# A change to a kernel

A Trainium2 kernel in Tile. Each change is traced through the code before it is run; then its result is given, and at the end why.

## The inputs

From the reference program:

~~~python
kernel_name = 'mk_conv_seq_d2_conv_nhwc256_111516'
def setup_inputs(seed: int = 0):
    np.random.seed(seed)
    _w = jnp.asarray
    def _rec_inputs():
        import jax
        import jax.numpy as jnp
        _gk = jax.random.key(seed)
        x = -0.0005207 + 1.001 * jax.random.normal(jax.random.fold_in(_gk, 1), (8, 32, 32, 256), jnp.float32)
        return x
    x = _rec_inputs()
    def _L0_conv_setup():
        import jax, jax.numpy as jnp
        import numpy as np
        N_CHANNELS = 256
        N_HEADS = 4
        key = jax.random.key(seed)
        k_x, k_qkv, k_out, k_b = jax.random.split(key, 4)
        C, h = (N_CHANNELS, N_HEADS)
        x = jax.random.normal(k_x, (8, 32, 32, C), dtype=jnp.float32)
        W_qkv = jax.random.normal(k_qkv, (C, h * C * 3), dtype=jnp.float32) * C ** (-0.5)
        W_out = jax.random.normal(k_out, (h * C, C), dtype=jnp.float32) * (h * C) ** (-0.5)
        b_out = jnp.zeros((C,), dtype=jnp.float32)
        return {'x': x, 'W_qkv': W_qkv, 'W_out': W_out, 'b_out': b_out}
    _L0_conv_all = _L0_conv_setup()
    _L0_conv_in = {k: v for k, v in _L0_conv_all.items() if k in ('W_qkv', 'W_out', 'b_out', )}
    del _L0_conv_all
    def _L1_conv_setup():
        import jax, jax.numpy as jnp
        import numpy as np
        key = jax.random.key(seed)
        ks = jax.random.split(key, 8)
        B, H, W, C = (4, 64, 64, 256)
        Ck = C // 8
        x = jax.random.normal(ks[0], (B, H, W, C), dtype=jnp.float32)
        Wf = jax.random.normal(ks[1], (C, Ck), dtype=jnp.float32) * (1.0 / np.sqrt(C))
        Wg = jax.random.normal(ks[2], (C, Ck), dtype=jnp.float32) * (1.0 / np.sqrt(C))
        Wh = jax.random.normal(ks[3], (C, C), dtype=jnp.float32) * (1.0 / np.sqrt(C))
        bf = jnp.zeros((Ck,), dtype=jnp.float32)
        bg = jnp.zeros((Ck,), dtype=jnp.float32)
        bh = jnp.zeros((C,), dtype=jnp.float32)
        gamma = jax.random.normal(ks[4], (), dtype=jnp.float32) * 0.1
        return {'x': x, 'Wf': Wf, 'bf': bf, 'Wg': Wg, 'bg': bg, 'Wh': Wh, 'bh': bh, 'gamma': gamma}
    _L1_conv_all = _L1_conv_setup()
    _L1_conv_in = {k: v for k, v in _L1_conv_all.items() if k in ('Wf', 'bf', 'Wg', 'bg', 'Wh', 'bh', 'gamma', )}
    del _L1_conv_all
    return {
        "x": x,
        "L0_conv_W_qkv": _L0_conv_in["W_qkv"],
        "L0_conv_W_out": _L0_conv_in["W_out"],
        "L0_conv_b_out": _L0_conv_in["b_out"],
        "L1_conv_Wf": _L1_conv_in["Wf"],
        "L1_conv_bf": _L1_conv_in["bf"],
        "L1_conv_Wg": _L1_conv_in["Wg"],
        "L1_conv_bg": _L1_conv_in["bg"],
        "L1_conv_Wh": _L1_conv_in["Wh"],
        "L1_conv_bh": _L1_conv_in["bh"],
        "L1_conv_gamma": _L1_conv_in["gamma"],
    }
~~~

## The kernel

This version passes the check below. Parts that the changes do not touch are left out, as marked.

~~~python
from contextlib import ExitStack
from functools import partial
import concourse.bass as bass
import concourse.tile as tile
from concourse import mybir
from concourse.bass import ts
from concourse import bass_isa
from concourse._compat import with_exitstack
F32 = mybir.dt.float32
AF = mybir.ActivationFunctionType
ALU = mybir.AluOpType
AX = mybir.AxisListType
PSUM = bass.MemoryType.PSUM
P = 128
@with_exitstack
def kernel_body(
    ctx: ExitStack,
    tc: tile.TileContext,
    x: bass.AP,
    w_qkv: bass.AP,
    w_out: bass.AP,
    b_out: bass.AP,
# ... lines 23 to 30 left out
):
    nc = tc.nc
    B, H, W, C = x.shape
    N = H * W
    HEADS = w_qkv.shape[1] // (3 * C)
    CK = w_f.shape[1]
    CC = C // P
    NT = N // P
    NB = 512
    NBLK = N // NB
    HT = NB // P
    HB = NB // 2
    HN = N // 2
    CV = C + 4
    SCALE = C ** (-0.5)
    SUM_LOW, SUM_HIGH = N / 8.0, N * 8.0
    x_v = x.rearrange("b h w c -> b (h w) c").rearrange("b (k p t) c -> b p k (t c)", p=P, t=HT)
    out_v = out.rearrange("b h w c -> b (h w) c").rearrange("b (k p t) c -> b p k (t c)", p=P, t=HT)
    const = ctx.enter_context(tc.tile_pool(name="const", bufs=1))
    pools = {}
    def open_pools(stack, name, sizes):
        made = {}
        for tag, bufs in sizes.items():
            psum = tag.startswith("ps")
            key = (tag if psum else "sb", bufs)
            if key not in made:
                more = dict(space=PSUM) if psum else {}
                made[key] = stack.enter_context(
                    tc.tile_pool(name=f"{name}_{key[0]}{bufs}", bufs=bufs, **more)
                )
            pools[tag] = made[key]
    def tile_of(tag, shape, name):
        return pools[tag].tile(shape, F32, tag=tag, name=name)
    rows, rows1 = {}, {}
    def load_x(b, parts=1):
        t = tile_of("rows", [P, NT, C], f"x_{b}")
        n = HT // parts
        for k in range(NBLK):
            for i in range(parts):
                nc.sync.dma_start(
                    t[:, k * HT + i * n : k * HT + (i + 1) * n, :].rearrange("p t c -> p (t c)"),
                    x_v[b][:, k, ts(i, n * C)],
                )
        rows[b] = t
    def identity():
        Q = 32
        t = const.tile([P, P], F32, tag="ident", name="ident")
        col = const.tile([P, Q], F32, tag="col", name="col")
        row = const.tile([P, Q], F32, tag="row", name="row")
        nc.vector.memset(col[:, 0:1], 0.0)
        w = 1
        while w < Q:
            nc.vector.tensor_scalar(col[:, w : 2 * w], col[:, :w], float(w), None, ALU.add)
            w *= 2
        nc.vector.transpose(row, col)
        nc.vector.memset(t, 0.0)
        for k in range(P // Q):
            r = ts(k, Q)
            nc.vector.tensor_tensor(t[r, r], col[r], row[r], ALU.is_equal)
        return t
    wqkv_v = w_qkv.rearrange("(cc p) d -> p cc d", p=P)
    wout_v = w_out.rearrange("(k p) c -> p k c", p=P)
    wh_sb = const.tile([P, CC, C], F32, tag="wh", name="wh_sb")
    wfg_sb = const.tile([P, CC, P], F32, tag="wfg", name="wfg_sb")
    bout_sb = const.tile([P, CC], F32, tag="bout", name="bout_sb")
    bfg_sb = const.tile([P, 1], F32, tag="bfg", name="bfg_sb")
    bh_sb = const.tile([P, C], F32, tag="bh", name="bh_sb")
    gamma_sb = const.tile([P, 1], F32, tag="gamma", name="gamma_sb")
    check = const.tile([P, NB], F32, tag="check", name="check")
    def load_rest():
        with nc.allow_non_contiguous_dma(reason="small bias vectors, loaded once"):
            nc.sync.dma_start(bout_sb, b_out.rearrange("(e p) -> p e", p=P))
            for r in range(P // CK):
                w, bias = (w_f, b_f) if r < P // CK // 2 else (w_g, b_g)
                nc.sync.dma_start(
                    wfg_sb[:, :, ts(r, CK)], w.rearrange("(cc p) k -> p cc k", p=P)
                )
                nc.sync.dma_start(bfg_sb[ts(r, CK), :], bias.unsqueeze(1))
            nc.sync.dma_start(wh_sb, w_h.rearrange("(cc p) d -> p cc d", p=P))
            nc.sync.dma_start(bh_sb, b_h.partition_broadcast(P))
            nc.sync.dma_start(gamma_sb, gamma.partition_broadcast(P))
    def copy_on(i, dst, src):
        if i % 2 == 0:
            nc.vector.tensor_copy(dst, src)
        else:
            nc.scalar.copy(dst, src)
    folded = {}
    weights = {}
    wblocks = {}
    def load_weights(h, tag):
        nw = CC * 3 * C
        t = tile_of(tag, [P, nw + CC * C], f"w_{h}")
        w = t[:, :nw].rearrange("p (c d) -> p c d", c=CC)
        wo = t[:, nw:].rearrange("p (c d) -> p c d", c=CC)
        nc.sync.dma_start(w, wqkv_v[:, :, ts(h, 3 * C)])
        nc.sync.dma_start(wo, wout_v[:, ts(h, CC), :])
        weights[h] = w, wo
    def sum_a(sums, a11, a12, a21, a22):
        tt = nc.vector.tensor_tensor
        s1, s2, s3, s4 = sums
# ... lines 131 to 135 left out
        ]
    def sum_b(sums, b11, b12, b21, b22):
        tt = nc.vector.tensor_tensor
        t1, t2, t3, t4 = sums
        return [
            partial(tt, t3, b22, b12, ALU.subtract),
            partial(tt, t1, b12, b11, ALU.subtract),
            partial(tt, t2, b22, t1, ALU.subtract),
            partial(tt, t4, b21, t2, ALU.subtract),
        ]
    def a_operands(blocks, sums):
        a11, a12, a21, a22 = blocks
        s1, s2, s3, s4 = sums
        return dict(zip((1, 2, 3, 4, 5, 6, 7), (a11, a12, s4, a22, s1, s2, s3)))
    def b_operands(blocks, sums):
        b11, b12, b21, b22 = blocks
        t1, t2, t3, t4 = sums
        return dict(zip((1, 2, 3, 4, 5, 6, 7), (b11, b21, b22, t4, t1, t2, t3)))
    def seven(name, width, parts, matmuls, outs, tags, copy, after=None):
        banks, sbs = {}, {}
        w = width // parts
        def bank(k):
            banks[k] = tile_of("ps", [P, NB], f"ps{k}_{name}")[:, :width]
        def product(k, number, first=False):
            for n, (i, lhsT, rhs) in enumerate(matmuls(number)):
                nc.tensor.matmul(
# ... lines 162 to 168 left out
        def scratch(k):
            sbs[k] = tile_of(tags[k], [P, width], f"{k}_{name}")
            return sbs[k]
        def shaped(ap):
            return ap.rearrange("p (k i) -> p k i", k=parts)
        def add(dst, k, other):
            nc.vector.tensor_tensor(dst, shaped(banks[k]), shaped(other), ALU.add)
        def one():
            for k, number in (("x", 1), ("y", 6), ("z", 5)):
                bank(k)
                product(k, number, True)
            nc.scalar.copy(scratch("e"), banks["x"])
            add(shaped(scratch("u")), "y", sbs["e"])
        def two():
            product("x", 2)
            product("y", 7)
            copy(outs["11"](), shaped(banks["x"]))
            add(shaped(scratch("v")), "y", sbs["e"])
            add(outs["22"](), "z", sbs["v"])
        def three():
            product("y", 4)
            product("z", 3)
            add(outs["21"](), "y", sbs["e"])
            add(outs["12"](), "z", sbs["u"])
            if after is not None:
                after()
        return [one, two, three]
    WIDE = dict(e="e", u="u", v="w")
    NARROW = dict(e="eh", u="uh", v="wh")
    def fold_weights(h):
        wT, hold = [], []
        folded[h] = []
        def turn(i, what):
            w, _ = weights[h]
            pt = tile_of("psm", [P, NB], f"pw{what}_{h}")
            for d in range(CC):
                for c in range(CC):
                    nc.tensor.transpose(
                        pt[:, d * C + c * P : d * C + (c + 1) * P],
                        w[:, c, i * C + d * P : i * C + (d + 1) * P],
                        ident,
                    )
            if i != 1:
                hold.append(tile_of(("m1", None, "y")[i], [P, N], f"w{what}T_{h}"))
            t = hold[-1][:, ts(i % 2, NB)]
            copy_on(i, t, pt)
            wT.append(t.rearrange("p (d c) -> p d c", d=CC))
        def multiply(i, what):
            wqT, wkT, wvT = wT
            pm = tile_of("psm", [P, NB], f"p{what}_{h}")
            for c in range(CC):
                for d in range(CC):
                    nc.tensor.matmul(
                        pm[:, ts(c, C)],
                        lhsT=(wqT, wvT)[i][:, d, ts(c, P)],
                        rhs=wkT[:, d, :] if i == 0 else weights[h][1][:, d, :],
                        start=(d == 0),
                        stop=(d == CC - 1),
                    )
            t = const.tile([P, CC, C], F32, tag=f"{what}{h}", name=f"{what}{h}")
            copy_on(i, t.rearrange("p c e -> p (c e)"), pm)
            folded[h].append(t)
            if i == 0:
                t4 = const.tile([P, 4, P], F32, tag=f"wt{h}", name=f"wt{h}")
                sums = [t4[:, k, :] for k in range(4)]
                blocks = [t[:, c, ts(e, P)] for c in range(CC) for e in range(CC)]
                run(sum_b(sums, *blocks))
                wblocks[h] = b_operands(blocks, sums)
        tasks = [partial(turn, i, what) for i, what in enumerate(("q", "k", "v"))]
        tasks += [partial(multiply, i, what) for i, what in enumerate(("wqk", "wvo"))]
        return tasks
    xT_of, x1T_of, xblocks, vblocks = {}, {}, {}, {}
    def transpose_rows(b, src, dst, layer):
        def task(k, c):
            if b not in dst:
                dst[b] = tile_of("xT", [P, CC, N], f"x{layer}T_{b}")
            pt = tile_of("psm", [P, NB], f"px{layer}_{b}_{k}_{c}")
            for t in range(HT):
                nc.tensor.transpose(
                    pt[:, ts(t, P)], src[b][:, k * HT + t, ts(c, P)], ident
                )
            copy_on(c, dst[b][:, c, ts(k, NB)], pt)
        return [partial(task, k, c) for k in range(NBLK) for c in range(CC)]
    def key_sums(b):
        made = {}
        def piece(i):
            if i == 0:
                xT = xT_of[b]
                t = tile_of("v", [P, 4, HN], f"xs_{b}")
                sums = [t[:, k, :] for k in range(4)]
                blocks = [xT[:, c, ts(k, HN)] for k in range(2) for c in range(CC)]
                made["l"] = sum_a(sums, *blocks)
                xblocks[b] = a_operands(blocks, sums)
            made["l"][i]()
        return [partial(piece, i) for i in range(4)]
    def value_sums(b):
        made = {}
        def piece(i):
            if i == 0:
                r = rows[b]
                t = tile_of("xt", [P, 3, NT // 2, P], f"xt_{b}")
                blocks = [r[:, ts(j, NT // 2), ts(c, P)] for j in range(2) for c in range(CC)]
                sums = [blocks[1]] + [t[:, k] for k in range(3)]
                made["l"] = sum_b(sums, *blocks)
                vblocks[b] = b_operands(blocks, sums)
            made["l"][i]()
        return [partial(piece, i) for i in range(4)]
    def project_T(name, w, width, src, evacuate):
        def task(k, d):
            m = min(P, width - d * P)
            pm = tile_of("psm", [P, NB], f"pm_{name}_{d}_{k}")
            for c in range(CC):
                nc.tensor.matmul(
                    pm[:m],
                    lhsT=w()[:, c, d * P : d * P + m],
                    rhs=src()[:, c, ts(k, NB)],
                    start=(c == 0),
                    stop=(c == CC - 1),
                )
            evacuate(d, k, pm[:m])
        return [
            partial(task, k, d) for k in range(NBLK) for d in range((width + P - 1) // P)
        ]
    def project_rows(name, w, src, evacuate):
        def task(t2):
            pm = tile_of("psm", [P, NB], f"pr_{name}_{t2}")
            for j in range(2):
                for c in range(CC):
                    nc.tensor.matmul(
                        pm[:, ts(j, C)],
                        lhsT=src()[:, c, ts(2 * t2 + j, P)],
                        rhs=w()[:, c, :],
                        start=(c == 0),
                        stop=(c == CC - 1),
                    )
            evacuate(t2, pm.rearrange("p (t c) -> p t c", c=C))
        return [partial(task, t2) for t2 in range(NT // 2)]
    def values_tile(name):
        v = tile_of("v", [P, NT, CV], name)
        nc.gpsimd.memset(v[:, :, C : C + 1], 1.0)
        return v
    class Layer0:
        def __init__(self, b, h):
            self.b, self.h, self.name = b, h, f"{b}_{h}"
            self.p, self.y, self.r = {}, {}, {}
        def queries(self):
            b, h = self.b, self.h
            def quarter(d, k):
                if d == 0 and k == 0:
                    self.q = tile_of("q", [P, CC, N], f"q_{self.name}")
                return self.q[:, d, ts(k, HN)].unsqueeze(1)
            def after():
                t = tile_of("qs", [P, 3, NBLK, HB], f"qs_{self.name}")
                q = self.q.rearrange("p c (k e i) -> p c e k i", k=NBLK, e=2)
                blocks = [q[:, c, e] for c in range(CC) for e in range(2)]
                sums = [blocks[1]] + [t[:, k] for k in range(3)]
                self.pieces = sum_b(sums, *blocks)
                self.blocks = b_operands(blocks, sums)
            def piece(k):
                self.pieces[k]()
            return seven(
                f"q_{self.name}", NB, 1,
                lambda number: [(0, wblocks[h][number], xblocks[b][number])],
                {
                    "11": lambda: quarter(0, 0), "12": lambda: quarter(1, 0),
                    "21": lambda: quarter(0, 1), "22": lambda: quarter(1, 1),
                },
                WIDE, nc.scalar.copy, after,
            ), [partial(piece, k) for k in range(4)]
        def scores(self, blk):
            half = NT // 2
            exp = partial(nc.scalar.activation, func=AF.Exp, scale=SCALE)
            tasks = []
            def p():
                if blk not in self.p:
                    self.p[blk] = tile_of("s", [P, NT, NB], f"p_{self.name}_{blk}")
                return self.p[blk]
            for g in range(0, half, 2):
                def out(j, e, g=g):
                    return p()[:, j * half + g : j * half + g + 2, ts(e, HB)]
                def after(g=g, out=out):
                    both = p()[:, half + g : half + g + 2, :]
                    exp(both, both)
                    exp(out(0, 1), out(0, 1))
                tasks += seven(
                    f"{self.name}_{blk}_{g}", NB, 2,
                    lambda number, g=g: [
                        (i, xblocks[self.b][number][:, ts(g + i, P)],
                         self.blocks[number][:, blk, :])
                        for i in range(2)
                    ],
                    {
                        "11": partial(out, 0, 0), "12": partial(out, 0, 1),
                        "21": partial(out, 1, 0), "22": partial(out, 1, 1),
                    },
                    WIDE, exp, after,
                )
            return tasks
        def sums(self, blk):
            n = f"{self.name}_{blk}"
            tt = nc.vector.tensor_tensor
            made = {}
            def start():
                half = NT // 2
                p = self.p[blk]
                blocks = [p[:, ts(j, half), ts(e, HB)] for e in range(2) for j in range(2)]
                t = tile_of("ss", [P, 2, half, HB], f"ss_{n}")
                s2 = tile_of("s2", [P, half, HB], f"s2_{n}")
                s3 = tile_of("s3", [P, half, HB], f"s3_{n}")
                sums = [t[:, 1], s2, s3, t[:, 0]]
                self.pblocks = a_operands(blocks, sums)
                made["t"], made["l"] = t, sum_a(sums, *blocks)
            def piece(i):
                if i == 0:
                    start()
                made["l"][i]()
            def first():
                t = made["t"]
                made["m"] = m = tile_of("m0", [P, 2, 2, HB], f"m_{n}")
                tt(m, t[:, :, 0:2, :], t[:, :, 2:4, :], ALU.add)
            def second():
                m = made["m"]
                made["r"] = r = tile_of("rs", [P, 2, HB], f"rs_{n}")
                tt(r, m[:, :, 0, :], m[:, :, 1, :], ALU.add)
                tt(r[:, 0, :], r[:, 0, :], r[:, 1, :], ALU.add)
                self.r[blk] = t = tile_of("rb", [P, NB], f"rb_{n}")
                nc.gpsimd.partition_all_reduce(
                    t, r.rearrange("p e i -> p (e i)"), P, bass_isa.ReduceOp.add
                )
            return [partial(piece, i) for i in range(4)] + [first, second]
        def invert(self, blk):
            r = self.r[blk]
            nc.vector.reciprocal(r, r)
            k = (self.b * HEADS + self.h) * NBLK + blk
            nc.sync.dma_start(check[k : k + 1, :], r[0:1, :])
        def products(self, blk):
            def out(c, e):
                if blk not in self.y:
                    self.y[blk] = tile_of("y", [P, CC, NB], f"y_{self.name}_{blk}")
                return self.y[blk][:, c, ts(e, HB)].unsqueeze(1)
            return seven(
                f"y_{self.name}_{blk}", HB, 1,
                lambda number: [
                    (0, vblocks[self.b][number][:, j, :], self.pblocks[number][:, j, :])
                    for j in range(NT // 2)
                ],
                {
                    "11": partial(out, 0, 0), "12": partial(out, 1, 0),
                    "21": partial(out, 0, 1), "22": partial(out, 1, 1),
                },
                NARROW, nc.scalar.copy,
            )
        def divide(self, blk):
            y = self.y[blk]
            nc.vector.tensor_tensor(
                y, y, self.r[blk].unsqueeze(1).broadcast_to([P, CC, NB]), ALU.mult
            )
        def project(self, blk):
            b = self.b
            def task(e):
                if b not in x1T_of:
                    x1T_of[b] = tile_of("xT", [P, CC, N], f"x1T_{b}")
                pm = tile_of("psm", [P, NB], f"po_{self.name}_{blk}_{e}")
                for c in range(CC):
                    nc.tensor.matmul(
                        pm,
                        lhsT=folded[self.h][1][:, c, ts(e, P)],
                        rhs=self.y[blk][:, c, :],
                        start=(c == 0),
                        stop=(c == CC - 1),
                    )
                acc = x1T_of[b][:, e, ts(blk, NB)]
                if self.h == 0:
                    nc.vector.scalar_tensor_tensor(
                        acc, pm, bout_sb[:, e : e + 1], xT_of[b][:, e, ts(blk, NB)],
                        ALU.add, ALU.add,
                    )
                else:
                    nc.vector.tensor_tensor(acc, acc, pm, ALU.add)
            return [partial(task, e) for e in range(CC)]
    class Layer1:
        scale = 1.0
        def __init__(self, b):
            self.b, self.name = b, f"{b}_l1"
            self.s = {}
        def store_fg(self, d, k, pm):
            low, high, n = slice(0, P // 2), slice(P // 2, P), ts(k, NB)
            for dst, own, other in ((self.f, low, high), (self.g, high, low)):
                nc.scalar.activation(dst[own, n], pm[own], AF.Identity, bias=bfg_sb[own])
                nc.vector.tensor_copy(dst[other, n], dst[own, n])
        def turn_back(self):
            b = self.b
            def task(t2):
                if t2 == 0:
                    rows1[b] = tile_of("rows", [P, NT, C], f"x1_{b}")
                pt = tile_of("psm", [P, NB], f"pt_{b}_{t2}")
                for j in range(2):
                    for c in range(CC):
                        nc.tensor.transpose(
                            pt[:, j * C + c * P : j * C + (c + 1) * P],
                            x1T_of[b][:, c, ts(2 * t2 + j, P)],
                            ident,
                        )
                nc.scalar.copy(
                    rows1[b][:, 2 * t2 : 2 * t2 + 2, :].rearrange("p t c -> p (t c)"), pt
                )
            return [partial(task, t2) for t2 in range(NT // 2)]
        def queries(self):
            b = self.b
            def start():
                t = tile_of("q", [P, 2, N], f"fg_{b}")
                self.f, self.g = t[:, 0, :], t[:, 1, :]
            return [start] + project_T(
                f"fg_{b}", lambda: wfg_sb, P, lambda: x1T_of[b], self.store_fg
            )
        def values(self):
            def start():
                self.v = values_tile(f"v_{self.name}")
            return [start] + project_rows(
                f"v_{self.name}", lambda: wh_sb, lambda: x1T_of[self.b],
                lambda t2, pm: nc.vector.scalar_tensor_tensor(
                    self.v[:, 2 * t2 : 2 * t2 + 2, :C], pm, gamma_sb,
                    bh_sb.unsqueeze(1).broadcast_to([P, 2, C]), ALU.mult, ALU.add,
                ),
            )
        def scores(self, blk):
            n = f"{self.name}_{blk}"
            four = P // CK
            soft = Softmax(self, blk)
            def task(j0):
                pms = []
                for r in range(four):
                    pm = tile_of("ps", [P, NB], f"ps_{n}_{j0 + r}")
                    nc.tensor.matmul(
                        pm,
                        lhsT=self.f[ts(r, CK), ts(j0 + r, P)],
                        rhs=self.g[ts(r, CK), ts(blk, NB)],
                        start=True,
                        stop=True,
                    )
                    pms.append(pm)
                for r, pm in enumerate(pms):
                    nc.scalar.copy(soft.tile()[:, j0 + r, :], pm)
                soft.have([(j0, j0 + 2), (j0 + 2, j0 + four)])
            return [partial(task, j0) for j0 in range(0, NT, four)], soft.pieces()
        def products(self, blk):
            return row_products(self, blk, rows1)
        def done(self, blk, ti):
            r = rows1[self.b]
            if self.b == B - 1 and blk == NBLK - 1:
# ... lines 519 to 523 left out
    class Softmax:
        def __init__(self, a, blk):
            self.a, self.blk, self.n = a, blk, f"{a.name}_{blk}"
            self.m = []
        def tile(self):
            if self.blk not in self.a.s:
                self.a.s[self.blk] = tile_of("s", [P, NT, NB], f"s_{self.n}")
            return self.a.s[self.blk]
        def have(self, pairs):
            s, m, n = self.tile(), self.m, self.n
            t = tile_of(f"m{len(m)}", [P, 2, NB], f"m{len(m)}_{n}")
            nc.vector.tensor_tensor(t, *[s[:, lo:hi, :] for lo, hi in pairs], ALU.max)
            m.append(t)
            if len(m) < 2:
                return
            nc.vector.tensor_tensor(m[0], m[0], m[1], ALU.max)
            smax = tile_of("rs", [P, NB], f"smax_{n}")
            nc.vector.tensor_tensor(smax, m[0][:, 0, :], m[0][:, 1, :], ALU.max)
            self.cmax = tile_of("rb", [P, NB], f"cmax_{n}")
            nc.gpsimd.partition_all_reduce(self.cmax, smax, P, bass_isa.ReduceOp.max)
        def pieces(self):
            def piece(k):
                q = NT // 4
                parts = [self.tile()[:, ts(i, q), :] for i in range(4)]
                if k < 4:
                    nc.vector.tensor_tensor(
                        parts[k], parts[k],
                        self.cmax.unsqueeze(1).broadcast_to([P, q, NB]), ALU.subtract,
                    )
                if k > 0:
                    nc.scalar.activation(
                        parts[k - 1], parts[k - 1], AF.Exp, scale=self.a.scale
                    )
            return [partial(piece, k) for k in range(5)]
    def row_products(a, blk, acc_rows):
        def task(ti):
            p, v = a.s[blk], a.v
            pm = tile_of("ps", [P, NB], f"pa_{a.name}_{blk}_{ti}")
            for j in range(NT):
                nc.tensor.matmul(
                    pm[:, : C + 1],
                    lhsT=p[:, j, ts(ti, P)],
                    rhs=v[:, j, : C + 1],
                    start=(j == 0),
                    stop=(j == NT - 1),
                )
            r = tile_of("r", [P, 1], f"r_{a.name}_{blk}_{ti}")
            nc.vector.reciprocal(r, pm[:, C : C + 1])
            acc = acc_rows[a.b][:, blk * HT + ti, :]
            nc.vector.scalar_tensor_tensor(acc, pm[:, :C], r, acc, ALU.mult, ALU.add)
            a.done(blk, ti)
        return [partial(task, ti) for ti in range(HT)]
    def run(*lists):
        for l in lists:
            for t in l:
                t()
    def weave(*lists):
        at = [
            (lo + (hi - lo) * (i + 0.5) / len(l), k, t)
            for k, (l, lo, hi) in enumerate(lists) for i, t in enumerate(l)
        ]
        for _, _, t in sorted(at, key=lambda x: x[:2]):
            t()
    fast = ExitStack()
    open_pools(fast, "f", dict(
        s=2, rows=2, xT=3, v=2, q=2, qs=2, xt=1, ss=1, s2=1, s3=1, m0=1, m1=1, rs=1, rb=2,
        y=1, e=2, u=2, w=2, eh=2, uh=2, wh=2, r=8, ps=6, psm=2,
    ))
    fast.enter_context(tc.manual_schedule(
        engines={mybir.EngineType.PE, mybir.EngineType.DVE, mybir.EngineType.Activation}
    ))
    load_x(0, 2)
    ident = identity()
    load_weights(0, "s")
    load_weights(1, "rows")
    load_weights(2, "v")
    load_weights(3, "s")
    load_rest()
    steps = []
    for b in range(B):
        units = [Layer0(b, h) for h in range(HEADS)] + ([Layer1(b - 1)] if b > 0 else [])
        steps += [(u, blk) for u in units for blk in range(NBLK)]
    final = Layer1(B - 1)
    first = steps[0][0]
    queries, qsums = first.queries()
    run(transpose_rows(0, rows, xT_of, 0), fold_weights(0), key_sums(0), queries, qsums)
    nc.vector.tensor_scalar(bh_sb, bh_sb, gamma_sb, None, ALU.mult)
    nc.vector.memset(check, 1.0 / N)
    run(value_sums(0))
    def is_l0(s):
        return s is not None and isinstance(s[0], Layer0)
    def step(k):
        return steps[k] if 0 <= k < len(steps) else None
    for i, (a, blk) in enumerate(steps):
        l0 = isinstance(a, Layer0)
        one, two, nxt = step(i - 1), step(i - 2), step(i + 1)
        lists = []
        if l0:
            lists.append((a.scores(blk), 0, 1))
            if a.h == 1 and blk == 0 and a.b + 1 < B:
                load_x(a.b + 1)
        else:
            tasks, pieces = a.scores(blk)
            lists.append((tasks, 0.02, 0.3))
            lists.append((pieces, 0.4, 1))
        if is_l0(one):
            u, k = one
            lists.append((u.sums(k), 0.08, 0.4))
            lists.append(([partial(u.invert, k)], 0.6, 0.7))
            lists.append((u.products(k), 0.42, 1.0))
        elif one is not None:
            lists.append((one[0].products(one[1]), 0.3, 1))
        if is_l0(two):
            u, k = two
            lists.append(([partial(u.divide, k)], 0, 0.04))
            lists.append((u.project(k), 0.05, 0.4))
        if i == 0:
            lists.append((fold_weights(1) + fold_weights(2) + fold_weights(3), 0, 1))
        if is_l0(nxt) and blk == NBLK - 1:
            queries, qsums = nxt[0].queries()
            lists.append((queries, 0.07, 0.39))
            lists.append((qsums, 0.45, 0.95))
        change = l0 and a.h == HEADS - 1
        if (change and a.b == 0 or not l0) and blk == 0 and a.b + (1 if l0 else 2) < B:
            b = a.b + (1 if l0 else 2)
            lists.append((transpose_rows(b, rows, xT_of, 0), 0.02, 0.35))
            lists.append((key_sums(b), 0.5, 0.8))
        if l0 and a.h == 0 and blk == 1 and a.b > 0:
            lists.append((value_sums(a.b), 0, 0.3))
        if change and blk == 1 and a.b > 0:
            lists.append((nxt[0].queries(), 0.05, 0.4))
        if not l0 and blk == 0:
            lists.append((a.values(), 0.1, 0.9))
        if not l0 and blk == 1:
            lists.append((a.turn_back(), 0, 0.25))
            if nxt is None:
                lists.append((final.queries(), 0.45, 1))
        weave(*lists)
    (s0, p0), (s1, p1) = final.scores(0), final.scores(1)
    prod, own, back = steps[-1][0].products(1), final.values(), final.turn_back()
    run(own[:1], s0[:1], prod[:1], s0[1:], own[1:2], prod[1:2])
    weave((own[2:] + prod[2:] + back, 0, 1), (s1, 0, 1), (p0, 0, 1))
    weave((final.products(0), 0, 1), (p1, 0, 1))
    run(final.products(1))
    good = tile_of("rs", [P, NB], "good")
    nc.vector.tensor_scalar(good, check, 1.0 / SUM_HIGH, None, ALU.is_ge)
    nc.vector.scalar_tensor_tensor(good, check, 1.0 / SUM_LOW, good, ALU.is_le, ALU.mult)
    count = const.tile([P, 1], F32, tag="count", name="count")
    nc.vector.tensor_reduce(count, good, op=ALU.add, axis=AX.X)
    total = const.tile([P, 1], F32, tag="total", name="total")
    nc.gpsimd.partition_all_reduce(total, count, P, bass_isa.ReduceOp.add)
    flag = const.tile([P, 1], mybir.dt.int32, tag="flag", name="flag")
    nc.vector.tensor_scalar(flag, total, P * NB - 0.5, None, ALU.is_lt)
    fast.close()
    bad = nc.values_load(flag[0:1, 0:1], min_val=0, max_val=1)
    class General0:
        scale = SCALE
        def __init__(self, b, h):
            self.b, self.h, self.name = b, h, f"g{b}_{h}"
            self.s = {}
        def store_q(self, d, k, pm):
            nc.scalar.copy(self.q[:, d, ts(k, NB)], pm)
        def head(self):
            self.q = tile_of("q", [P, CC, N], f"q_{self.name}")
# ... lines 688 to 691 left out
            self.v = values_tile(f"v_{self.name}")
            run(project_rows(
                f"v_{self.name}", lambda: folded[self.h][1], lambda: xT_of[self.b],
                self.store_v,
            ))
        def store_v(self, t2, pm):
            v = self.v[:, 2 * t2 : 2 * t2 + 2, :C]
            if self.h == 0:
                nc.vector.tensor_tensor(
                    v, pm, bias.unsqueeze(1).broadcast_to([P, 2, C]), ALU.add
                )
            else:
                nc.vector.tensor_copy(v, pm)
        def scores(self, blk):
            soft = Softmax(self, blk)
            def task(j0):
                for j in range(j0, j0 + 4):
                    pm = tile_of("ps", [P, NB], f"ps_{self.name}_{blk}_{j}")
                    for c in range(CC):
                        nc.tensor.matmul(
                            pm,
                            lhsT=xT_of[self.b][:, c, ts(j, P)],
                            rhs=self.q[:, c, ts(blk, NB)],
                            start=(c == 0),
                            stop=(c == CC - 1),
                        )
                    nc.scalar.copy(soft.tile()[:, j, :], pm)
                soft.have([(j0, j0 + 2), (j0 + 2, j0 + 4)])
            return [partial(task, j0) for j0 in range(0, NT, 4)], soft.pieces()
        def done(self, blk, ti):
            pass
    with tc.If(bad > 0), ExitStack() as general:
        open_pools(general, "g", dict(
            s=2, rows=2, xT=2, v=2, q=2, m0=1, m1=1, rs=1, rb=2, r=8, bias=1, ps=6, psm=2,
        ))
        for d in (rows, rows1, xT_of, x1T_of):
            d.clear()
        bias = tile_of("bias", [P, C], "bias")
        with nc.allow_non_contiguous_dma(reason="a bias vector, loaded once"):
            nc.sync.dma_start(bias, b_out.partition_broadcast(P))
        for b in range(B):
            load_x(b)
            rows1[b] = rows[b]
            run(transpose_rows(b, rows, xT_of, "g0"))
            for h in range(HEADS):
                a = General0(b, h)
                a.head()
                for blk in range(NBLK):
                    run(*a.scores(blk), row_products(a, blk, rows))
            run(transpose_rows(b, rows, x1T_of, "g1"))
            a = Layer1(b)
            a.name = f"g{b}_l1"
# ... lines 744 to 746 left out
_INS = [
# ... lines 748 to 752 left out
_OUTS = [((8, 32, 32, 256), "float32")]
def kernel(**inputs):
# ... lines 755 to 761 left out
    for name in _INS:
        a = _np.ascontiguousarray(inputs[name])
        arrays[f"in_{name}_dram"] = a
        args.append(nc.dram_tensor(f"in_{name}_dram", a.shape, _mybir.dt.from_np(a.dtype), kind="ExternalInput").ap())
    for i, (shape, dtype) in enumerate(_OUTS):
        dt = _mybir.dt.from_np(_np.dtype(dtype))
        args.append(nc.dram_tensor(f"out_{i}_dram", shape, dt, kind="ExternalOutput").ap())
# ... lines 769 to 774 left out
~~~

## The check

Each version is built for the chip and then run in the instruction-level simulator with its race detector on. The run must end, and the outputs must be finite and agree with the reference within bounds. A version can fail by a data race, a semaphore race, a deadlock, NaN or inf, wrong values, a read of memory that it has not written, or a refusal by the build. The simulator fills memory that was never written with NaN and refuses most reads of bytes that still belong to an earlier tile. Tile gives a tile its slot at its first write; tiles of one tag take their slots in the order in which the code first writes them, while other ready work may be reordered; a deadlock over slots is found when the kernel is built. The race detector takes semaphore waits and drains, with what follows from them, as order. Queue order serves between TensorE's matmuls and transposes, except in the row-tile case below; on another engine it does not order a compute instruction's write after an earlier compute instruction's read, whatever the distance. It also counts as data races, when nothing orders them, two engines on one PSUM bank and 32-partition quadrant, reads included; two matmuls from different row tiles of one tiling mode into one bank and quadrant; and two Pool instructions in which different Q7 cores both read or both write the same 16 partitions, the cores being counted from each operand's start partition. A wait on an engine's compute instruction covers its earlier compute instructions. Most reads of SBUF or PSUM bytes last written under another tensor's name are refused, padding included.

## Change 1, to the kernel above

~~~diff
--- before.py
+++ after.py
@@ -51,10 +51,10 @@
     def open_pools(stack, name, sizes):
         made = {}
         for tag, bufs in sizes.items():
-            psum = tag.startswith("ps")
-            key = (tag if psum else "sb", bufs)
+            space = PSUM if tag.startswith("ps") else bass.MemoryType.DRAM if tag == "line" else None
+            key = (tag if space else "sb", bufs)
             if key not in made:
-                more = dict(space=PSUM) if psum else {}
+                more = dict(space=space) if space else {}
                 made[key] = stack.enter_context(
                     tc.tile_pool(name=f"{name}_{key[0]}{bufs}", bufs=bufs, **more)
                 )
@@ -92,14 +92,14 @@
     wout_v = w_out.rearrange("(k p) c -> p k c", p=P)
     wh_sb = const.tile([P, CC, C], F32, tag="wh", name="wh_sb")
     wfg_sb = const.tile([P, CC, P], F32, tag="wfg", name="wfg_sb")
-    bout_sb = const.tile([P, CC], F32, tag="bout", name="bout_sb")
+    bout_sb = const.tile([P, C], F32, tag="bout", name="bout_sb")
     bfg_sb = const.tile([P, 1], F32, tag="bfg", name="bfg_sb")
     bh_sb = const.tile([P, C], F32, tag="bh", name="bh_sb")
     gamma_sb = const.tile([P, 1], F32, tag="gamma", name="gamma_sb")
-    check = const.tile([P, NB], F32, tag="check", name="check")
+    inverse = const.tile([P, B * HEADS * NBLK * HT], F32, tag="inverse", name="inverse")
     def load_rest():
         with nc.allow_non_contiguous_dma(reason="small bias vectors, loaded once"):
-            nc.sync.dma_start(bout_sb, b_out.rearrange("(e p) -> p e", p=P))
+            nc.sync.dma_start(bout_sb, b_out.partition_broadcast(P))
             for r in range(P // CK):
                 w, bias = (w_f, b_f) if r < P // CK // 2 else (w_g, b_g)
                 nc.sync.dma_start(
@@ -194,7 +194,7 @@
                 after()
         return [one, two, three]
     WIDE = dict(e="e", u="u", v="w")
-    NARROW = dict(e="eh", u="uh", v="wh")
+    NARROW = dict(e="eh", u="uh", v="w")
     def fold_weights(h):
         wT, hold = [], []
         folded[h] = []
@@ -209,7 +209,7 @@
                         ident,
                     )
             if i != 1:
-                hold.append(tile_of(("m1", None, "y")[i], [P, N], f"w{what}T_{h}"))
+                hold.append(tile_of("y", [P, N], f"w{what}T_{h}"))
             t = hold[-1][:, ts(i % 2, NB)]
             copy_on(i, t, pt)
             wT.append(t.rearrange("p (d c) -> p d c", d=CC))
@@ -247,7 +247,7 @@
                 nc.tensor.transpose(
                     pt[:, ts(t, P)], src[b][:, k * HT + t, ts(c, P)], ident
                 )
-            copy_on(c, dst[b][:, c, ts(k, NB)], pt)
+            nc.scalar.copy(dst[b][:, c, ts(k, NB)], pt)
         return [partial(task, k, c) for k in range(NBLK) for c in range(CC)]
     def key_sums(b):
         made = {}
@@ -266,13 +266,22 @@
         def piece(i):
             if i == 0:
                 r = rows[b]
-                t = tile_of("xt", [P, 3, NT // 2, P], f"xt_{b}")
+                t = tile_of("xt", [P, 4, NT // 2, P], f"xt_{b}")
                 blocks = [r[:, ts(j, NT // 2), ts(c, P)] for j in range(2) for c in range(CC)]
-                sums = [blocks[1]] + [t[:, k] for k in range(3)]
+                sums = [t[:, k] for k in range(4)]
                 made["l"] = sum_b(sums, *blocks)
                 vblocks[b] = b_operands(blocks, sums)
             made["l"][i]()
         return [partial(piece, i) for i in range(4)]
+    def residual(b):
+        def piece(i):
+            if i == 0:
+                rows1[b] = tile_of("rows", [P, NT, C], f"x1_{b}")
+            nc.vector.tensor_tensor(
+                rows1[b][:, ts(i, 2), :], rows[b][:, ts(i, 2), :],
+                bout_sb.unsqueeze(1).broadcast_to([P, 2, C]), ALU.add,
+            )
+        return [partial(piece, i) for i in range(NT // 2)]
     def project_T(name, w, width, src, evacuate):
         def task(k, d):
             m = min(P, width - d * P)
@@ -311,6 +320,7 @@
         def __init__(self, b, h):
             self.b, self.h, self.name = b, h, f"{b}_{h}"
             self.p, self.y, self.r = {}, {}, {}
+            self.first = (b * HEADS + h) * NBLK * HT
         def queries(self):
             b, h = self.b, self.h
             def quarter(d, k):
@@ -388,19 +398,22 @@
                 tt(m, t[:, :, 0:2, :], t[:, :, 2:4, :], ALU.add)
             def second():
                 m = made["m"]
-                made["r"] = r = tile_of("rs", [P, 2, HB], f"rs_{n}")
+                r = tile_of("rs", [P, 2, HB], f"rs_{n}")
                 tt(r, m[:, :, 0, :], m[:, :, 1, :], ALU.add)
                 tt(r[:, 0, :], r[:, 0, :], r[:, 1, :], ALU.add)
-                self.r[blk] = t = tile_of("rb", [P, NB], f"rb_{n}")
+                t = tile_of("rb", [P, NB], f"rb_{n}")
                 nc.gpsimd.partition_all_reduce(
                     t, r.rearrange("p e i -> p (e i)"), P, bass_isa.ReduceOp.add
                 )
-            return [partial(piece, i) for i in range(4)] + [first, second]
+                line = tile_of("line", [1, NB], f"line_{n}")
+                nc.sync.dma_start(line, t[0:1, :])
+                self.r[blk] = st = tile_of("st", [P, HT], f"st_{n}")
+                with nc.allow_non_contiguous_dma(reason="a row of sums turns into columns"):
+                    nc.sync.dma_start(st, line.rearrange("o (t p) -> p (o t)", p=P))
+            return [partial(piece, i) for i in range(4)], [first, second]
         def invert(self, blk):
-            r = self.r[blk]
-            nc.vector.reciprocal(r, r)
-            k = (self.b * HEADS + self.h) * NBLK + blk
-            nc.sync.dma_start(check[k : k + 1, :], r[0:1, :])
+            n = self.first + blk * HT
+            nc.vector.reciprocal(inverse[:, n : n + HT], self.r[blk])
         def products(self, blk):
             def out(c, e):
                 if blk not in self.y:
@@ -418,34 +431,27 @@
                 },
                 NARROW, nc.scalar.copy,
             )
-        def divide(self, blk):
-            y = self.y[blk]
-            nc.vector.tensor_tensor(
-                y, y, self.r[blk].unsqueeze(1).broadcast_to([P, CC, NB]), ALU.mult
-            )
         def project(self, blk):
             b = self.b
-            def task(e):
-                if b not in x1T_of:
-                    x1T_of[b] = tile_of("xT", [P, CC, N], f"x1T_{b}")
-                pm = tile_of("psm", [P, NB], f"po_{self.name}_{blk}_{e}")
-                for c in range(CC):
-                    nc.tensor.matmul(
-                        pm,
-                        lhsT=folded[self.h][1][:, c, ts(e, P)],
-                        rhs=self.y[blk][:, c, :],
-                        start=(c == 0),
-                        stop=(c == CC - 1),
+            def task(t2):
+                pm = tile_of("psm", [P, NB], f"po_{self.name}_{blk}_{t2}")
+                for j in range(2):
+                    for c in range(CC):
+                        nc.tensor.matmul(
+                            pm[:, ts(j, C)],
+                            lhsT=self.y[blk][:, c, ts(2 * t2 + j, P)],
+                            rhs=folded[self.h][1][:, c, :],
+                            start=(c == 0),
+                            stop=(c == CC - 1),
+                        )
+                for j in range(2):
+                    ti = 2 * t2 + j
+                    n = self.first + blk * HT + ti
+                    acc = rows1[b][:, blk * HT + ti, :]
+                    nc.vector.scalar_tensor_tensor(
+                        acc, pm[:, ts(j, C)], inverse[:, n : n + 1], acc, ALU.mult, ALU.add
                     )
-                acc = x1T_of[b][:, e, ts(blk, NB)]
-                if self.h == 0:
-                    nc.vector.scalar_tensor_tensor(
-                        acc, pm, bout_sb[:, e : e + 1], xT_of[b][:, e, ts(blk, NB)],
-                        ALU.add, ALU.add,
-                    )
-                else:
-                    nc.vector.tensor_tensor(acc, acc, pm, ALU.add)
-            return [partial(task, e) for e in range(CC)]
+            return [partial(task, t2) for t2 in range(HT // 2)]
     class Layer1:
         scale = 1.0
         def __init__(self, b):
@@ -456,23 +462,6 @@
             for dst, own, other in ((self.f, low, high), (self.g, high, low)):
                 nc.scalar.activation(dst[own, n], pm[own], AF.Identity, bias=bfg_sb[own])
                 nc.vector.tensor_copy(dst[other, n], dst[own, n])
-        def turn_back(self):
-            b = self.b
-            def task(t2):
-                if t2 == 0:
-                    rows1[b] = tile_of("rows", [P, NT, C], f"x1_{b}")
-                pt = tile_of("psm", [P, NB], f"pt_{b}_{t2}")
-                for j in range(2):
-                    for c in range(CC):
-                        nc.tensor.transpose(
-                            pt[:, j * C + c * P : j * C + (c + 1) * P],
-                            x1T_of[b][:, c, ts(2 * t2 + j, P)],
-                            ident,
-                        )
-                nc.scalar.copy(
-                    rows1[b][:, 2 * t2 : 2 * t2 + 2, :].rearrange("p t c -> p (t c)"), pt
-                )
-            return [partial(task, t2) for t2 in range(NT // 2)]
         def queries(self):
             b = self.b
             def start():
@@ -531,7 +520,7 @@
             return self.a.s[self.blk]
         def have(self, pairs):
             s, m, n = self.tile(), self.m, self.n
-            t = tile_of(f"m{len(m)}", [P, 2, NB], f"m{len(m)}_{n}")
+            t = tile_of(("m0", "y")[len(m)], [P, 2, NB], f"m{len(m)}_{n}")
             nc.vector.tensor_tensor(t, *[s[:, lo:hi, :] for lo, hi in pairs], ALU.max)
             m.append(t)
             if len(m) < 2:
@@ -586,8 +575,8 @@
             t()
     fast = ExitStack()
     open_pools(fast, "f", dict(
-        s=2, rows=2, xT=3, v=2, q=2, qs=2, xt=1, ss=1, s2=1, s3=1, m0=1, m1=1, rs=1, rb=2,
-        y=1, e=2, u=2, w=2, eh=2, uh=2, wh=2, r=8, ps=6, psm=2,
+        s=2, rows=4, xT=2, v=2, q=2, qs=2, xt=1, ss=1, s2=1, s3=1, m0=1, rs=1, rb=1,
+        y=2, e=2, u=2, w=1, eh=1, uh=1, st=2, r=8, line=4, ps=6, psm=2,
     ))
     fast.enter_context(tc.manual_schedule(
         engines={mybir.EngineType.PE, mybir.EngineType.DVE, mybir.EngineType.Activation}
@@ -608,7 +597,6 @@
     queries, qsums = first.queries()
     run(transpose_rows(0, rows, xT_of, 0), fold_weights(0), key_sums(0), queries, qsums)
     nc.vector.tensor_scalar(bh_sb, bh_sb, gamma_sb, None, ALU.mult)
-    nc.vector.memset(check, 1.0 / N)
     run(value_sums(0))
     def is_l0(s):
         return s is not None and isinstance(s[0], Layer0)
@@ -620,23 +608,29 @@
         lists = []
         if l0:
             lists.append((a.scores(blk), 0, 1))
-            if a.h == 1 and blk == 0 and a.b + 1 < B:
+            if a.h == 2 and blk == 0 and a.b + 1 < B:
                 load_x(a.b + 1)
+            if a.h == 0 and blk == 1:
+                lists.append((residual(a.b), 0.3, 1))
+                if a.b > 0:
+                    lists.append((value_sums(a.b), 0, 0.3))
         else:
             tasks, pieces = a.scores(blk)
             lists.append((tasks, 0.02, 0.3))
             lists.append((pieces, 0.4, 1))
         if is_l0(one):
             u, k = one
-            lists.append((u.sums(k), 0.08, 0.4))
-            lists.append(([partial(u.invert, k)], 0.6, 0.7))
-            lists.append((u.products(k), 0.42, 1.0))
+            sums, keys = u.sums(k)
+            lists.append((sums[:2], 0.08, 0.32))
+            lists.append((sums[2:], 0.4, 0.7))
+            lists.append((keys, 0.7, 0.95))
+            lists.append((u.products(k), 0.4, 1.0))
         elif one is not None:
             lists.append((one[0].products(one[1]), 0.3, 1))
         if is_l0(two):
             u, k = two
-            lists.append(([partial(u.divide, k)], 0, 0.04))
-            lists.append((u.project(k), 0.05, 0.4))
+            lists.append(([partial(u.invert, k)], 0.34, 0.36))
+            lists.append((u.project(k), 0.4, 0.8))
         if i == 0:
             lists.append((fold_weights(1) + fold_weights(2) + fold_weights(3), 0, 1))
         if is_l0(nxt) and blk == NBLK - 1:
@@ -648,32 +642,36 @@
             b = a.b + (1 if l0 else 2)
             lists.append((transpose_rows(b, rows, xT_of, 0), 0.02, 0.35))
             lists.append((key_sums(b), 0.5, 0.8))
-        if l0 and a.h == 0 and blk == 1 and a.b > 0:
-            lists.append((value_sums(a.b), 0, 0.3))
-        if change and blk == 1 and a.b > 0:
-            lists.append((nxt[0].queries(), 0.05, 0.4))
+        if change and a.b > 0:
+            if blk == 0:
+                lists.append((transpose_rows(a.b - 1, rows1, x1T_of, 1), 0.02, 0.4))
+            else:
+                lists.append((nxt[0].queries(), 0.05, 0.4))
         if not l0 and blk == 0:
             lists.append((a.values(), 0.1, 0.9))
-        if not l0 and blk == 1:
-            lists.append((a.turn_back(), 0, 0.25))
-            if nxt is None:
-                lists.append((final.queries(), 0.45, 1))
+        if nxt is None:
+            lists.append((transpose_rows(B - 1, rows1, x1T_of, 1), 0.82, 0.9))
+            lists.append((final.queries(), 0.9, 1))
         weave(*lists)
+    count = const.tile([P, 1], F32, tag="count", name="count")
+    total = const.tile([P, 1], F32, tag="total", name="total")
+    flag = const.tile([P, 1], mybir.dt.int32, tag="flag", name="flag")
+    def judge():
+        n = inverse.shape[1]
+        good = tile_of("rs", [P, n], "good")
+        nc.vector.tensor_scalar(good, inverse, 1.0 / SUM_HIGH, None, ALU.is_ge)
+        nc.vector.scalar_tensor_tensor(good, inverse, 1.0 / SUM_LOW, good, ALU.is_le, ALU.mult)
+        nc.vector.tensor_reduce(count, good, op=ALU.add, axis=AX.X)
+        nc.gpsimd.partition_all_reduce(total, count, P, bass_isa.ReduceOp.add)
+    def decide():
+        n = inverse.shape[1]
+        nc.vector.tensor_scalar(flag, total, P * n - 0.5, None, ALU.is_lt)
     (s0, p0), (s1, p1) = final.scores(0), final.scores(1)
-    prod, own, back = steps[-1][0].products(1), final.values(), final.turn_back()
+    prod, own = steps[-1][0].products(1), final.values()
     run(own[:1], s0[:1], prod[:1], s0[1:], own[1:2], prod[1:2])
-    weave((own[2:] + prod[2:] + back, 0, 1), (s1, 0, 1), (p0, 0, 1))
-    weave((final.products(0), 0, 1), (p1, 0, 1))
+    weave((own[2:] + prod[2:], 0, 1), (s1, 0, 1), (p0, 0, 1))
+    weave((final.products(0), 0, 1), (p1, 0, 0.9), ([judge, decide], 0.9, 1))
     run(final.products(1))
-    good = tile_of("rs", [P, NB], "good")
-    nc.vector.tensor_scalar(good, check, 1.0 / SUM_HIGH, None, ALU.is_ge)
-    nc.vector.scalar_tensor_tensor(good, check, 1.0 / SUM_LOW, good, ALU.is_le, ALU.mult)
-    count = const.tile([P, 1], F32, tag="count", name="count")
-    nc.vector.tensor_reduce(count, good, op=ALU.add, axis=AX.X)
-    total = const.tile([P, 1], F32, tag="total", name="total")
-    nc.gpsimd.partition_all_reduce(total, count, P, bass_isa.ReduceOp.add)
-    flag = const.tile([P, 1], mybir.dt.int32, tag="flag", name="flag")
-    nc.vector.tensor_scalar(flag, total, P * NB - 0.5, None, ALU.is_lt)
     fast.close()
     bad = nc.values_load(flag[0:1, 0:1], min_val=0, max_val=1)
     class General0:
@@ -698,7 +696,7 @@
             v = self.v[:, 2 * t2 : 2 * t2 + 2, :C]
             if self.h == 0:
                 nc.vector.tensor_tensor(
-                    v, pm, bias.unsqueeze(1).broadcast_to([P, 2, C]), ALU.add
+                    v, pm, bout_sb.unsqueeze(1).broadcast_to([P, 2, C]), ALU.add
                 )
             else:
                 nc.vector.tensor_copy(v, pm)
@@ -722,13 +720,10 @@
             pass
     with tc.If(bad > 0), ExitStack() as general:
         open_pools(general, "g", dict(
-            s=2, rows=2, xT=2, v=2, q=2, m0=1, m1=1, rs=1, rb=2, r=8, bias=1, ps=6, psm=2,
+            s=2, rows=2, xT=2, v=2, q=2, m0=1, y=1, rs=1, rb=2, r=8, ps=6, psm=2,
         ))
         for d in (rows, rows1, xT_of, x1T_of):
             d.clear()
-        bias = tile_of("bias", [P, C], "bias")
-        with nc.allow_non_contiguous_dma(reason="a bias vector, loaded once"):
-            nc.sync.dma_start(bias, b_out.partition_broadcast(P))
         for b in range(B):
             load_x(b)
             rows1[b] = rows[b]
~~~

### Trace

1. Hunks in order.
 - `open_pools`: a DRAM space for tag `line`.
 - Constants: `bout_sb` becomes [P, C], loaded by partition broadcast; `check` gives way to `inverse` [P, 8·4·2·4 = 256].
 - `NARROW` v uses tag `w`; `fold_weights` holds both its tiles in `y`; `transpose_rows` copies on ScalarE only.
 - `value_sums`: `xt` has four planes. New `residual` writes `rows1[b]`.
 - `sums` returns two lists, and the sums travel through `line` to `st`. `invert` writes four columns of `inverse`.
 - `divide` and `turn_back` go; `project` produces rows.
 - Softmax's second maximum uses `y`. Pools: rows=4, xT=2, rb=1, y=2, w=eh=uh=1, st=2, line=4.
 - Main loop retimed; `judge`/`decide` inside the last weaves; general branch uses `bout_sb` and y=1.

2. Does SBUF still fit? Per partition, fast pools in bytes: s 32768, rows 32768, xT 16384, v 2·8320 = 16640, q 16384, qs 12288, xt 8192, ss 8192, s2 and s3 8192, m0 4096, rs 2048, rb 2048, y 8192, e and u 8192, w 2048, eh and uh 2048. Sum 180480. Constants: ident 512, col/row 256, wh 2048, wfg 1024, bout 1024, bh 1024, inverse 1024, four heads of wqk+wvo+wt 24576. Sum 31488. Small tiles padded to 32 bytes: r 8, st 2, bfg, gamma, count, total, flag: 480. Total 212448. The Trainium skill's SBUF page gives about 208 KiB usable, 212992 bytes. It fits by a few hundred bytes, which is thin. PSUM stays at 6+2 banks.

3. Is the new matrix product right? Before, `folded[h][1]` was lhsT and y the moving operand, giving [e, n]. Now `lhsT=self.y[blk][:, c, ts(2 * t2 + j, P)]` and rhs is [P, 256], giving [n, e]. The output `pm[:, ts(j, C)]` fills 256 columns; two groups share one bank. Group j=1's start clears bits only, as the PSUM page says, and group 0 is already finished, so its data remain. DVE reads the bank after both through the tracked tile.

4. Do row indices agree? x row k·512+p·4+t sits at partition p, index k·4+t, and `transpose_rows` puts it in column k·512+t·128+p. A sum for column t·128+p goes through `line.rearrange("o (t p) -> p (o t)", p=P)` to `st[p, t]`. `project` scales by `inverse[:, n]` with n = first+blk·4+ti and adds to `rows1[b][:, blk * HT + ti, :]`. For b=7, h=3, blk=1, ti=3: 248+4+3 = 255, the last column. Merging (o t) is legal: o has count 1. The indices match.

5. Are the line and st transfers ordered and legal? The DRAM tile is written by one DMA and read by the next, under the same tile name, so Tile's dependency puts a completion wait between them. The strided source is inside `allow_non_contiguous_dma`. Step k's sums are emitted in step k+1 at 0.8875 and `invert` runs in step k+2 at 0.35, so two `st` slots suffice.

6. Does `residual` see the original x? `sum_b` formerly wrote t1 over `blocks[1]`; now `sums = [t[:, k] for k in range(4)]` leaves rows intact. `rows1[b]` is made in step (b,0) blk 1; its first `project` is one step later. For b=1, step (1,0) blk 1 still projects (0,3) blk 1 into `rows1[0]`, which exists. Writer precedes reader.

7. Can four rows slots deadlock? In step (b,2): x_b, x1_b, x1_{b-1}, and the load of x_{b+1}: four. x_{b-1}'s last product ran in the first step after (b-1,3) blk 1. x1_{b-2} ended with the row products in (b,0) blk 0. x1_b's first write in (b,0) blk 1 sees at most x_b, x1_{b-1}, x1_{b-2}. At the start w_1 is folded in step 0, before x1_0. No cycle.

8. xT with two slots: in (b+1,3) blk 0, x1T_b is written while xT_{b+1} lives; xT_b ended with (b,3) blk 1 scores, since `project` no longer reads it. In Layer1(b) blk 0, xT_{b+2} takes xT_{b+1}'s slot, whose scores ended a step earlier. At the end x1T_7 starts at 0.82, after `project` tasks at 0.5 and 0.7 and after x1T_6's values. It closes.

9. y with two slots: y(k) gets its first write at 0.7 of step k+1 and is read until 0.7 of step k+2, when y(k+1) takes the other. Layer1's maximum at 0.23 takes the second slot and is consumed at once on DVE, before y(3,1) at 0.7. In step 0 each fold takes two tiles, freed by its own multiplies; products begin in step 1.

10. rb with one slot: in Layer1 blk 0, `cmax` is subtracted at 0.46 to 0.82, and the sums tile follows at 0.8875. In the first of the two closing weaves p0's subtractions are at 0.1, 0.3, 0.5, 0.7, and s1's second task makes the next cmax at 0.75. The order is safe by 0.05. m0 and rs are used at 0.09 to 0.23, then at 0.76 and 0.89. w, eh and uh each finish within one `seven` call before the next of their tag.

11. Do products find their sums? `one` is at 0.5, `two` at 0.7, `three` at 0.9; the four sum pieces come at 0.14, 0.26, 0.475, 0.625. `sum_a`'s order is left out, but s1 and s2 can serve s4, which of the products only `three` needs, and any order has three pieces by 0.475. If s4 came before s3, s3 at 0.625 still precedes `two`. The key sums at 0.76 follow all four.

12. Queries and scores share six ps banks as earlier; in Layer1 blk 1 the tasks at 0.23 can want a seventh bank, which an already issued ScalarE copy or the queued copy of the first score frees. No wait runs backwards.

13. Does the judgement read only written bytes? `invert` of (7,3) blk 1 runs in the last loop step, so all 256 columns exist before `judge`. Good entries count 128·256 against `P * n - 0.5`. `flag` is written by `decide` before `fast.close()`. The general branch opens m0 and y, which Softmax needs, and `bout_sb` is a constant loaded earlier.

14. No fault was found. The riskiest new access is the DRAM turn from `line` to `st`, closed by the tracked write of `line`; next come the few hundred spare bytes of SBUF and the rb hand-over, closed by 0.7 before 0.75. `done` and `sum_a` are partly unseen. A pass is expected.

Verdict before the run: it passes the check (chance of passing: 79 in 100).

### Result

The version deadlocked.

~~~text
DeadlockException: Deadlock detected!
Tile s_7_l1_1_11848 (needed by I-11849, InstTensorCopy from kernel.py::500) is waiting for a slot of tag 's' of pool 'f_sb2' (bufs=2); all of that tag's slots are held by s_6_l1_1_11626, s_7_l1_0_11777.
Tile ps_7_l1_1_5_11887 (needed by I-11888, InstMatmult from kernel.py::491) is waiting for a slot of tag 'ps' of pool 'f_ps6' (bufs=6); all of that tag's slots are held by pa_6_l1_1_2_11871, ps_7_l1_1_0_11840, ps_7_l1_1_1_11842, ps_7_l1_1_2_11844, ps_7_l1_1_3_11846, ps_7_l1_1_4_11885.
If the tiles on a line above must be live at the same time, raise bufs= for their tag or give some of them another tag.
  line 764, in kernel: with _tile.TileContext(nc) as tc:
~~~

## Trying a fix

Both `s` slots are held by s_6_l1_1, read until `prod[3]`, and s_7_l1_0. Removing `back` cut the first list of the second-to-last phase from nine items to five, so `prod[2]` and `prod[3]` moved from 0.39 and 0.5 to 0.7 and 0.9, while `s1` stayed at 0.25 and 0.75. The first `s1` task's copies need the slot. Its maximum blocks VectorE, so pa_6_l1_1_2 cannot be released. Banks ps_7_l1_1_0 to 3, pa_2 and ps_4 make six; ps_5 waits on TensorE in front of the `prod[3]` that would free s_6_l1_1. `prod[3]` must be issued before the second `s1` task. Placing `prod[2:]` before `own[2:]` supplies that without another 16 KiB slot.

~~~diff
--- before.py
+++ after.py
@@ -670,5 +670,5 @@
     prod, own = steps[-1][0].products(1), final.values()
     run(own[:1], s0[:1], prod[:1], s0[1:], own[1:2], prod[1:2])
-    weave((own[2:] + prod[2:], 0, 1), (s1, 0, 1), (p0, 0, 1))
+    weave((prod[2:] + own[2:], 0, 1), (s1, 0, 1), (p0, 0, 1))
     weave((final.products(0), 0, 1), (p1, 0, 0.9), ([judge, decide], 0.9, 1))
     run(final.products(1))
~~~

The products now stand at 0.1 and 0.3. At 0.3 four score banks and one product bank are held, at most six if pa_2 is still draining, so `prod[3]` can finish and free `s`. The values at 0.5, 0.7 and 0.9 still precede `final.products(0)`. The `rb` order 0.7 before 0.75 is unchanged. No space is added; a race or wrong value hidden behind the build failure remains the main risk. Chance of passing: 84 in 100.

The patched version passed the check.

The pass confirms that moving the products to 0.1 and 0.3 cures the fault for the check; the patched version was not run on a chip. The first `s1` task still precedes `prod[3]`, so the margin is the `ps` banks: four scores and at most two products. `own[2:]` gives up its early places. "second-to-last phase" is wrong: it is the first of the two closing weaves, with another `weave` and a `run` after it.

## Why change 1 failed

The deciding rule is in the code and the message: a slot's last reader must not be queued behind work that cannot go on until that slot is free. The in-order queues are likely what `manual_schedule` gives for the three engines. Before the change, the four tasks of `back` kept both products between the two `s1` tasks, where the two spare `ps` banks were enough for them.

On a chip. The build stops while the instructions are being ordered, so no program exists and nothing reaches a chip.

The trace in hindsight. No step counted tag `s` in the closing weaves. Step 10 computed this very weave, "p0's subtractions are at 0.1, 0.3, 0.5, 0.7" and the second `s1` task at 0.75, but only for `rb`. Step 12 took up the six `ps` banks only inside the loop and ended "No wait runs backwards"; in the closing weave the queued ScalarE copies cannot free their banks, because their own target has no slot. Step 14's pass rests on that gap.

The printed code showed it: `s=2`, two live score tiles, and `prod[3]` at 0.9 after both `s1` tasks. The patched version keeps `rb` in the order that step 10 gave. The space sum of step 2 recounts correctly to 212448.

To carry over. When a list of such a `weave` changes its length, recompute every position in it, and for each full tag check that the last reader of the slot to be reused is not queued behind work that cannot go on without that slot. Here that means that it is queued before the waiting scores have filled the PSUM banks.
